# A change to a kernel

A Trainium2 kernel in raw Bass for eight cores. Each change is traced through the code before it is run; then its result is given, and at the end why.

## The inputs

From the reference program:

~~~python
kernel_name = 'mk_dlrm_tower_d1_rec_r8_9b49f5'
~~~

The reference program's inputs, by name, type and shape, before any split over the cores:

~~~text
dense_ctx: float32 [1024, 16]
ids: int32 [1024, 39]
tbl_0: float32 [1250, 16]
tbl_1: float32 [12500, 16]
tbl_2: float32 [1250, 16]
tbl_3: float32 [125000, 16]
tbl_4: float32 [12500, 16]
tbl_5: float32 [1000, 16]
tbl_6: float32 [12500, 16]
tbl_7: float32 [125000, 16]
tbl_8: float32 [1250, 16]
tbl_9: float32 [125000, 16]
tbl_10: float32 [1000, 16]
tbl_11: float32 [12500, 16]
tbl_12: float32 [1000, 16]
tbl_13: float32 [1250, 16]
tbl_14: float32 [125000, 16]
tbl_15: float32 [1250, 16]
tbl_16: float32 [12500, 16]
tbl_17: float32 [1000, 16]
tbl_18: float32 [125000, 16]
tbl_19: float32 [1250, 16]
tbl_20: float32 [1000, 16]
tbl_21: float32 [125000, 16]
tbl_22: float32 [125000, 16]
tbl_23: float32 [1000, 16]
tbl_24: float32 [125000, 16]
tbl_25: float32 [1000, 16]
tbl_26: float32 [12500, 16]
tbl_27: float32 [125000, 16]
tbl_28: float32 [125000, 16]
tbl_29: float32 [1000, 16]
tbl_30: float32 [12500, 16]
tbl_31: float32 [125000, 16]
tbl_32: float32 [1000, 16]
tbl_33: float32 [125000, 16]
tbl_34: float32 [12500, 16]
tbl_35: float32 [125000, 16]
tbl_36: float32 [12500, 16]
tbl_37: float32 [125000, 16]
tbl_38: float32 [1000, 16]
W_top1: float32 [400, 512]
b_top1: float32 [512]
W_top2: float32 [512, 256]
b_top2: float32 [256]
W_top3: float32 [256, 1]
L0_rec_f0: float32 [1521, 128]
L0_rec_f1: float32 [4992, 128]
L0_rec_f2: float32 [4992, 128]
~~~

## The kernel

This version passes the check below. Parts that the changes do not touch are left out, as marked.

~~~python
from contextlib import ExitStack
import concourse.bass as bass
from concourse import mybir
ALU = mybir.AluOpType
ACT = mybir.ActivationFunctionType
AX = mybir.AxisListType
F32 = mybir.dt.float32
F32R = mybir.dt.float32r
I32 = mybir.dt.int32
CORES = 8
BATCH = 1024
ROWS = BATCH // CORES
P = 128
F = 39
D = 16
M = 128
CR = P // D
CHUNKS = ROWS // CR
BLOCKS = [[0], [1]] + [[c, c + 1] for c in range(2, CHUNKS - 2, 2)] + [[CHUNKS - 2], [CHUNKS - 1]]
NB = len(BLOCKS)
WIDEST = 2 * P
HID1, HID2 = 512, 256
H1T, H2T = HID1 // P, HID2 // P
SH = 3
L0 = 7
XP = F + 1
KR = SH * XP
COPIES = -(-(KR + SH * (L0 - 1)) // F)
PARTS = ((0, 3), (3, 6), (6, 7))
NP = len(PARTS)
FIELDS_AT_ONCE = {1: 13, 2: 8}
GATHERS = [-(-F // FIELDS_AT_ONCE[len(b)]) for b in BLOCKS]
GATHERS_BEFORE = 15
GATHERS_IN = [4, 3, 5, 5, 5, 5, 0, 0, 0, 0]
assert GATHERS_BEFORE + sum(GATHERS_IN) == sum(GATHERS) and len(GATHERS_IN) == NB
GATHER0 = [sum(GATHERS[:b]) for b in range(NB)]
ONCHIP = 2
IDS_FIRST = GATHER0[ONCHIP]
FG = FIELDS_AT_ONCE[1]
FU = 4
GROUPS = -(-F // FU)
UNITS = [(b, c, g) for b in range(NB) for g in range(GROUPS) for c in BLOCKS[b]]
UNIT0 = [sum(GROUPS * len(x) for x in BLOCKS[:b]) for b in range(NB)]
UR = 5
PR = 8
AR = 2
W1_PIECES = [(0, 8), (8, 16), (16, 24), (24, 32), (32, 36), (36, F)]
HALF = P // 2
HR = CR // 2
WARM_FIRST, WARM_SECOND, WARM_NEXT, WARM_LAST = 10, 1, 1, 2
W1_BY_POOL = {12: (4, 5)}
LATE_FROM, LATE_AT_ONCE = 5, 3
def fields_of(g):
    return min(FU, F - FU * g)
ALONE = {0: (1, 3, 5, 6, 8), 1: (1, 3, 5, 7, 9), CHUNKS - 2: (3, 5, 7, 8, 9), CHUNKS - 1: (3, 5, 7, 8)}
def on_vector(c, g):
    if g == 0:
        return False
    if c in ALONE:
        return g in ALONE[c]
    return c % 2 == 0
VECTOR = [u for u in UNITS if on_vector(*u[1:])]
VECTOR_OF = {c: [u for u in VECTOR if u[1] == c] for c in range(CHUNKS)}
SUMMED = [c for c in range(CHUNKS) if VECTOR_OF[c]]
SEEDS = [u for u in UNITS if u[1] in SUMMED and u[2] == 0]
POOLED = [u for u in UNITS if u not in VECTOR and u not in SEEDS]
POOLED_OF = {c: [u for u in POOLED if u[1] == c] for c in range(CHUNKS)}
BY_POOL = [c for c in range(CHUNKS) if POOLED_OF[c]]
LAST = CHUNKS - 1
MIXED = [c for c in BY_POOL if c in SUMMED]
JOINED = [c for c in MIXED if c < 2]
FOLDED = [c for c in BY_POOL if c not in MIXED or c in JOINED]
BY_VECTOR = [c for c in SUMMED if c not in JOINED]
MERGE_GROUPS = (4,)
MERGED = {(b, c, g): (b, c, g + 1) for b in range(2, NB) for c in BLOCKS[b][1:] for g in MERGE_GROUPS}
SUMMANDS_OF = {c: [u for u in POOLED_OF[c] if u not in MERGED and u != UNITS[-1]] for c in range(CHUNKS)}
ADDED = [u for u in POOLED if u in SUMMANDS_OF[u[1]][1:]]
def weighed(u, fields=None):
    at = VECTOR.index(u)
    return sum(fields_of(v[2]) for v in VECTOR[:at]) + (fields_of(u[2]) if fields is None else fields)
def additions(u):
    mine = SUMMANDS_OF[u[1]]
    return ADDED.index(mine[1] if u == mine[0] else u) + 1
def merges(b):
    return [u for u in MERGED if u[0] == b]
def width(b):
    return P * len(BLOCKS[b])
def row0(b):
    return CR * BLOCKS[b][0]
def gather_rows(b, i):
    at = FIELDS_AT_ONCE[len(BLOCKS[b])]
    return min(at, F - at * i) * CR * len(BLOCKS[b])
PE_TURN, PE_G, PE_L0 = 1, 9.5, (5, 6, 8)
DVE_Z, DVE_M0, DVE_SUMS = (0, 0.5, 1.5), 8, 8.5
POOL_JOIN = 0
ACT_COLS, ACT_M0, ACT_G = 1, 7.5, (9.5, 9.5)
FIRST_TURN, FIRST_ROT, FIRST_M0, FIRST_DIAG = 1, 3, (8, 8), 6
FIRST_SPREAD, FIRST_COLS = 0, 1
FIRST_Z, FIRST_L0 = (3, 3, 4), (6, 7, 8)
W1_AFTER = {1: (2,), 4: (3,)}
ACT_DIAG, MERGE_LATER = 6.5, 3
def place(b, tenths):
    return int(tenths * len(BLOCKS[b]) * GROUPS / 10)
def parts_at(b, tenths, first):
    return [t if b == 0 else place(b, t) for t in (first if b == 0 else tenths)]
def cin_tower(nc, a, out):
    with ExitStack() as ctx:
        def sb(name, shape, dt=F32):
            return ctx.enter_context(nc.sbuf_tensor(name, shape, dt))
        def ps(name, shape):
            return ctx.enter_context(nc.psum_tensor(name, shape, F32))
        def sem(name):
            return ctx.enter_context(nc.semaphore(name))
        w0 = sb("w0", [P, L0, M])
# ... lines 115 to 123 left out
        ident = sb("ident", [P, P])
# ... lines 125 to 130 left out
        field_sel = sb("field_sel", [P, P // CR])
        e_x = sb("e_x", [P, F // FG, P])
        x_wrap = sb("x_wrap", [P, 4 * F])
        x_base = sb("x_base", [P, KR])
        base_sb = sb("base_sb", [P, P])
# ... lines 136 to 139 left out
        x_cols = sb("x_cols", [P, CHUNKS, F])
        prod = sb("prod", [P, PR, FU, M])
        acc_p = sb("acc_p", [P, AR, FU, M])
        half = sb("half", [P, 2, M])
# ... lines 144 to 149 left out
        h1 = sb("h1", [P, H1T, ROWS])
        h2 = sb("h2", [P, H2T, ROWS])
        y = sb("y", [1, ROWS])
        w1_in = g2[:, 0:F]
        w0_swapped = prod[:, 0:2].rearrange("p a f m -> p (a f) m")[:, 0:L0]
        u_ps = ps("u_ps", [P, UR, FU * M])
        m0_ps = ps("m0_ps", [P, 512])
        g_ps = [ps("g_ps_low", [P, 512]), ps("g_ps_high", [P, 512])]
        x_dram = {b: nc.dram_tensor(f"x_block{b}", (COPIES * F, CR * len(BLOCKS[b]), D), F32, kind="Internal").ap()
                  for b in range(ONCHIP, NB)}
        s_ids_first = sem("s_ids_first")
        s_ids = sem("s_ids")
        s_at_row = sem("s_at_row")
        s_ident = sem("s_ident")
        s_sel = sem("s_sel")
        s_e_x = sem("s_e_x")
        s_wrap = sem("s_wrap")
        s_rot = sem("s_rot")
        s_base_sb = sem("s_base_sb")
        s_gather = [sem(f"s_gather{col}") for col in range(sum(GATHERS))]
# ... lines 170 to 172 left out
        s_w0_in = sem("s_w0_in")
        s_masks = sem("s_masks")
        s_w1_in = [sem(f"s_w1_in{p}") for p in range(len(W1_PIECES))]
        s_w0 = sem("s_w0")
# ... lines 177 to 181 left out
        s_cols = sem("s_cols")
        s_z = sem("s_z")
# ... lines 184 to 186 left out
        s_sums0 = sem("s_sums0")
        s_u = sem("s_u")
# ... lines 189 to 213 left out
        LATE = [*((w2[:, lo:hi], a["w2"][:, lo:hi]) for lo, hi in W1_PIECES),
                (wt1[:], a["wt1"]), (wt1_ctx[:], a["wt1_ctx"]), (wt2[:], a["wt2"]),
                (wt3[:], a["wt3"]), (bt1[:], a["bt1"]), (bt2[:], a["bt2"]), (ctx_t[:], a["ctx"])]
        assert len(LATE) <= LATE_AT_ONCE * (NB - LATE_FROM)
        def load_w1(eng, p):
            lo, hi = W1_PIECES[p]
            half = (lo + hi + 1) // 2
            eng.dma_start(w1_in[:, lo:half], a["w1"][:, lo:half]).then_inc(s_w1_in[p], 16)
            eng.dma_start(w1_in[:, half:hi], a["w1"][:, half:hi]).then_inc(s_w1_in[p], 16)
        def load_w0(eng, dst, src):
            half = L0 // 2
            eng.dma_start(dst[0:KR, 0:half], src[:, 0:half]).then_inc(s_w0_in, 16)
            eng.dma_start(dst[0:KR, half:L0], src[:, half:L0]).then_inc(s_w0_in, 16)
        def h1_bank(m):
            return (u_ps[:, (len(UNITS) - UR + m) % UR] if m else m0_ps)[:, 0:ROWS]
        base_ps = m0_ps[:, 2 * P:3 * P]
        def rotated(k0, k1):
            j, at = (0, k0) if k1 <= 3 else (1, k0 - 3)
            return g_ps[j][:, P * at:P * (at + k1 - k0)].rearrange("p (k n) -> p k n", n=P)
        def wait_m1(eng, c):
            if c in BY_VECTOR:
                eng.wait_ge(s_sum, BY_VECTOR.index(c) + 1)
            else:
                eng.wait_ge(s_fold, FOLDED.index(c) + 1)
# ... lines 238 to 247 left out
        def _(sp):
            def store_x(b):
                rows, at = CR * len(BLOCKS[b]), FIELDS_AT_ONCE[len(BLOCKS[b])]
                for i in range(GATHERS[b]):
                    n, col = gather_rows(b, i), GATHER0[b] + i
                    sp.wait_ge(s_gather[col], 16)
                    sp.dma_start(bass.AP(x_dram[b].tensor, at * i * rows * D, [[D, n], [F * rows * D, COPIES], [1, D]]),
                                 emb[0:n, col, :].unsqueeze(1).broadcast_to([n, COPIES, D])).then_inc(s_stored[b], 16)
            def load_x(b):
                sp.wait_ge(s_stored[b], 16 * GATHERS[b])
                if b >= ONCHIP + 2:
                    sp.wait_ge(s_z, NP * (b - 1))
                    sp.wait_ge(s_turned, b - 1)
                n, slot = width(b), b % 2
                k1 = PARTS[0][1]
                for k, done in ((range(0, k1), s_x[b]), (None, s_x[b]), (range(k1, L0), s_x_rest[b])):
                    if k is None:
                        sp.dma_start(x_rot[0:KR, slot, L0, 0:n],
                                     bass.AP(x_dram[b].tensor, 0, [[0, SH], [n, XP], [1, n]])).then_inc(done, 16)
                    else:
                        sp.dma_start(x_rot[0:KR, slot, k.start:k.stop, 0:n],
                                     bass.AP(x_dram[b].tensor, SH * n * k.start, [[n, KR], [SH * n, len(k)], [1, n]]))\
                            .then_inc(done, 16)
            sp.dma_start(ids[:, :, 0:IDS_FIRST], a["ids"][:, :, 0:IDS_FIRST]).then_inc(s_ids_first, 16)
            sp.dma_start(ident[:], a["ident"]).then_inc(s_ident, 16)
            sp.dma_start(mask[:], a["mask"]).then_inc(s_masks, 16)
            sp.dma_start(ids[:, :, IDS_FIRST:], a["ids"][:, :, IDS_FIRST:]).then_inc(s_ids, 16)
            store_x(ONCHIP)
            for b in range(ONCHIP, NB):
                load_x(b)
                if b >= LATE_FROM:
                    for dst, src in LATE[LATE_AT_ONCE * (b - LATE_FROM):LATE_AT_ONCE * (b - LATE_FROM + 1)]:
                        sp.dma_start(dst, src).then_inc(s_late, 16)
                if b + 1 < NB:
                    store_x(b + 1)
            sp.wait_ge(s_y, 1)
            sp.dma_start(out, y[:]).then_inc(s_out, 16)
            sp.wait_ge(s_out, 16)
        @block.gpsimd
        def _(pool):
            def gather(b, i):
                n, col = gather_rows(b, i), GATHER0[b] + i
                nc.gpsimd.indirect_dma_start(
                    emb[0:n, col, :], None, a["tables"],
                    bass.IndirectOffsetOnAxis(ap=at_row[0:n, col:col + 1], axis=0)).then_inc(s_gather[col], 16)
            def add(u):
                b, c, g = u
                n, nth = fields_of(g), SUMMANDS_OF[c].index(u)
                place_in = BY_POOL.index(c)
                slot = place_in % AR
                pool.wait_ge(s_prod, POOLED.index(u) + 1)
                for merged in (v for v in MERGED if MERGED[v] == u):
                    pool.wait_ge(s_merged, list(MERGED).index(merged) + 1)
                if nth == 1:
                    if place_in >= AR:
                        old = BY_POOL[place_in - AR]
                        if old in FOLDED:
                            pool.wait_ge(s_half, FOLDED.index(old) + 1)
                        else:
                            pool.wait_ge(s_join, MIXED.index(old) + 1)
                    before = prod[:, POOLED.index(SUMMANDS_OF[c][0]) % PR, 0:n]
                else:
                    pool.wait_ge(s_add, additions(SUMMANDS_OF[c][nth - 1]))
                    before = acc_p[:, slot, 0:n]
                nc.gpsimd.tensor_tensor(acc_p[:, slot, 0:n], before, prod[:, POOLED.index(u) % PR, 0:n], ALU.add)\
                    .then_inc(s_add, 1)
            def fold(c):
                nth, slot = FOLDED.index(c), BY_POOL.index(c) % AR
                pool.wait_ge(s_add, additions(SUMMANDS_OF[c][-1]))
                if c in JOINED:
                    pool.wait_ge(s_acc, weighed(VECTOR_OF[c][-1]))
                    nc.gpsimd.tensor_tensor(acc_p[:, slot], acc_p[:, slot], acc_v[:, SUMMED.index(c) % AR], ALU.add)\
                        .then_inc(s_join, 1)
                    pool.wait_ge(s_join, MIXED.index(c) + 1)
                if nth > 0:
                    pool.wait_ge(s_fold, nth)
                nc.gpsimd.tensor_tensor(half[:], acc_p[:, slot, 0:2], acc_p[:, slot, 2:4], ALU.add).then_inc(s_half, 1)
                pool.wait_ge(s_half, nth + 1)
                nc.gpsimd.tensor_tensor(m1[:, c], half[:, 0], half[:, 1], ALU.add).then_inc(s_fold, 1)
            def w1_low(p):
                lo, hi = W1_PIECES[p]
                pool.wait_ge(s_w1_hi, p + 1)
                nc.gpsimd.tensor_tensor(w1_lo[:, lo:hi], w1_in[:, lo:hi], w1_hi[:, lo:hi].bitcast(F32),
                                        ALU.subtract).then_inc(s_w1_lo[p], 1)
# ... lines 332 to 342 left out
                gather(*todo.pop(0))
                for p in W1_BY_POOL.get(n, ()):
                    w1_low(p)
            for b in range(NB):
                mine = [u for u in POOLED if u[0] == b]
                for n, u in enumerate(mine):
                    if u in ADDED:
                        add(u)
                    share = GATHERS_IN[b]
                    for _ in range(share * (n + 1) // len(mine) - share * n // len(mine)):
                        gather(*todo.pop(0))
                    if u[1] in FOLDED and u[1] not in JOINED and u == POOLED_OF[u[1]][-1]:
                        fold(u[1])
                    if b > 0 and n == POOL_JOIN:
                        for c in BLOCKS[b - 1]:
                            if c in JOINED:
                                fold(c)
            assert not todo
        @block.scalar
        def _(act):
            def copy(dst, src, **kw):
                return nc.scalar.activation(dst, src, ACT.Copy, **kw)
            def move_cols(b):
                n, c0 = len(BLOCKS[b]), BLOCKS[b][0]
                act.wait_ge(s_turned, b + 1)
                if b < ONCHIP:
                    act.wait_ge(s_wrap, 2 * b + 1)
                copy(x_cols[:, c0:c0 + n, :], m0_ps[:, 0:F * n].rearrange("p (c f) -> p c f", f=F)).then_inc(s_cols, 1)
            def copy_base(b):
                act.wait_ge(s_rot, 3 * b + 1)
                if b > 0:
                    act.wait_ge(s_z, NP * b)
                copy(base_sb[0:KR], base_ps[0:KR]).then_inc(s_base_sb, 1)
            def m0_high(b):
                act.wait_ge(s_l0, b + 1)
                if b >= 2:
                    act.wait_ge(s_u, UNIT0[b - 1])
                copy(m0_hi[:, b % 2, 0:width(b)], m0_ps[:, 0:width(b)]).then_inc(s_m0_hi, 1)
            def move_g(b, j):
                n = len(BLOCKS[b])
                act.wait_ge(s_g, 2 * b + j + 1)
                to = g2[:, :, row0(b):row0(b) + CR * n].rearrange("p f (c j r) -> p c j f r", j=2, r=HR)[:, :, j]
                copy(to, g_ps[j][:, 0:n * (F + 1) * HR].rearrange("p (c f r) -> p c f r", c=n, r=HR))\
                    .then_inc(s_g2, 1)
            def diagonal(b):
                cs = slice(BLOCKS[b][0], BLOCKS[b][-1] + 1)
                act.wait_ge(s_cols, b + 1)
                for r in range(HR):
                    copy(x_diag[:, cs, 0:F, r], x_cols[:, cs, :], scale=mask[:, r:r + 1]).then_inc(s_diag, 1)
            def weigh(u):
                b, c, g = u
                i = UNITS.index(u)
                act.wait_ge(s_cols, b + 1)
                if u in SEEDS:
                    nth = SEEDS.index(u)
                    to, done = acc_v[:, nth % AR], s_seed
                    if nth >= AR:
                        old = SUMMED[nth - AR]
                        if old in JOINED:
                            act.wait_ge(s_join, MIXED.index(old) + 1)
                        else:
                            act.wait_ge(s_sum, BY_VECTOR.index(old) + 1)
                else:
                    nth = POOLED.index(u)
                    to, done = prod[:, nth % PR], s_prod
                    if nth >= PR:
                        if POOLED[nth - PR] in MERGED:
                            act.wait_ge(s_merged, list(MERGED).index(POOLED[nth - PR]) + 1)
                        else:
                            act.wait_ge(s_add, additions(POOLED[nth - PR]))
                act.wait_ge(s_u, i + 1)
                for f in range(fields_of(g)):
                    last = copy(to[:, f], u_ps[:, i % UR, M * f:M * (f + 1)],
                                scale=x_cols[:, c, FU * g + f:FU * g + f + 1])
                last.then_inc(done, 1)
            def w1_high(p):
                lo, hi = W1_PIECES[p]
                act.wait_ge(s_w1_in[p], 32)
                copy(w1_hi[:, lo:hi], w1_in[:, lo:hi]).then_inc(s_w1_hi, 1)
            act.wait_ge(s_ids_first, 16)
            load_w0(act, w0, a["w0"])
            load_w1(act, 0)
            load_w0(act, w0_swapped, a["w0_swapped"])
            for p in range(1, len(W1_PIECES)):
                load_w1(act, p)
            w1_high(0)
            move_cols(0)
            copy_base(0)
            w1_high(1)
            m0_high(0)
            w1_high(2)
            w1_high(3)
            act.wait_ge(s_masks, 16)
            for b in range(NB):
                for n, u in enumerate(x for x in UNITS if x[0] == b):
                    if b + 1 < NB:
                        if n == place(b, ACT_COLS):
                            move_cols(b + 1)
                        if b == 0 and n == FIRST_ROT:
                            copy_base(1)
                        if n == (place(b, ACT_M0) if b > 0 else FIRST_M0[0]):
                            m0_high(b + 1)
                    if n == (FIRST_DIAG if b == 0 else place(b, ACT_DIAG) if b + 1 < NB else 0):
                        diagonal(b)
                    for j in range(2):
                        if 0 < b < NB - 2 and n == place(b, ACT_G[j]):
                            move_g(b - 1, j)
                    if u not in VECTOR:
                        weigh(u)
                    if b == 0 and n == 1:
                        w1_high(4)
                        w1_high(5)
            for b in range(NB - 3, NB):
                for j in range(2):
                    move_g(b, j)
            act.wait_ge(s_late, 16 * len(LATE))
            for m in range(1, H1T, 2):
                act.wait_ge(s_h1_ps, m + 1)
# ... lines 461 to 464 left out
        def _(dve):
            def products(b, p):
                k0, k1 = PARTS[p]
                n, w = KR, width(b)
                if b < ONCHIP:
                    if p < 2:
                        dve.wait_ge(s_rot, 3 * b + p + 2)
                    if p == 0:
                        dve.wait_ge(s_base_sb, b + 1)
                    shifted, base = rotated(k0, k1)[0:n], base_sb[0:n].unsqueeze(1)
                else:
                    if p == 0:
                        dve.wait_ge(s_x[b], 32)
                    if p == 1:
                        dve.wait_ge(s_x_rest[b], 16)
                    shifted, base = x_rot[0:n, b % 2, k0:k1, 0:w], x_rot[0:n, b % 2, L0:L0 + 1, 0:w]
                if b > 0:
                    dve.wait_ge(s_l0, b)
                nc.vector.tensor_tensor(z[0:n, k0:k1, 0:w], shifted, base.broadcast_to([n, k1 - k0, w]), ALU.mult)\
                    .then_inc(s_z, 1)
            def selectors():
                dve.wait_ge(s_ident, 16)
                nc.vector.tensor_reduce(row_sel[:], ident[:].rearrange("p (f r) -> p r f", r=CR), AX.X, ALU.add)\
                    .then_inc(s_sel, 1)
                nc.vector.tensor_reduce(field_sel[:], ident[:].rearrange("p (f r) -> p f r", r=CR), AX.X, ALU.add)\
                    .then_inc(s_sel, 1)
            def spread_rows(b, i):
                n, col = gather_rows(b, i), GATHER0[b] + i
                dve.wait_ge(s_gather[col], 16)
                dve.wait_ge(s_sel, 2)
                if b > 0:
                    dve.wait_ge(s_turned, b)
                nc.vector.tensor_tensor(e_x[0:n, i].rearrange("p (r d) -> p r d", d=D),
                                        emb[0:n, col].unsqueeze(1).broadcast_to([n, CR, D]),
                                        row_sel[0:n].unsqueeze(2).broadcast_to([n, CR, D]), ALU.mult).then_inc(s_e_x, 1)
            def wrap_cols(b):
                dve.wait_ge(s_turned, b + 1)
                if b > 0:
                    dve.wait_ge(s_rot, 3 * b)
                nc.vector.tensor_copy(x_wrap[:].rearrange("p (w f) -> p w f", f=F),
                                      m0_ps[:, 0:F].unsqueeze(1).broadcast_to([P, 4, F])).then_inc(s_wrap, 1)
                dve.wait_ge(s_wrap, 2 * b + 1)
                nc.vector.tensor_copy(x_base[:].rearrange("p (s f) -> p s f", f=XP),
                                      x_wrap[:, 0:XP].unsqueeze(1).broadcast_to([P, SH, XP])).then_inc(s_wrap, 1)
            def m0_low(b):
                w = width(b)
                dve.wait_ge(s_m0_hi, b + 1)
                nc.vector.tensor_tensor(m0_lo[:, b % 2, 0:w], m0_ps[:, 0:w], m0_hi[:, b % 2, 0:w].bitcast(F32),
                                        ALU.subtract).then_inc(s_m0_lo, 1)
            def layer0_sums(b):
                nc.vector.tensor_reduce(sums0[:, row0(b):row0(b) + CR * len(BLOCKS[b])],
                                        m0_ps[:, 0:width(b)].rearrange("p (r d) -> p r d", d=D), AX.X, ALU.add)\
                    .then_inc(s_sums0, 1)
            def weigh(u):
                b, c, g = u
                i, slot = UNITS.index(u), SUMMED.index(c) % AR
                nth = VECTOR_OF[c].index(u)
                dve.wait_ge(s_cols, b + 1)
                if nth == 0:
                    dve.wait_ge(s_seed, SUMMED.index(c) + 1)
                dve.wait_ge(s_u, i + 1)
                for f in range(fields_of(g)):
                    acc = acc_v[:, slot, f]
                    if nth > 0:
                        dve.wait_ge(s_acc, weighed(VECTOR_OF[c][nth - 1], f + 1))
                    nc.vector.scalar_tensor_tensor(acc, u_ps[:, i % UR, M * f:M * (f + 1)],
                                                   x_cols[:, c, FU * g + f:FU * g + f + 1], acc, ALU.mult, ALU.add)\
                        .then_inc(s_acc, 1)
            def merge(u):
                one, other = POOLED.index(u), POOLED.index(MERGED[u])
                dve.wait_ge(s_prod, max(one, other) + 1)
                nc.vector.tensor_tensor(prod[:, other % PR], prod[:, one % PR], prod[:, other % PR], ALU.add)\
                    .then_inc(s_merged, 1)
            def join(c, upto):
                acc = acc_v[:, SUMMED.index(c) % AR]
                dve.wait_ge(s_acc, weighed(VECTOR_OF[c][upto - 1]))
                dve.wait_ge(s_add, additions(SUMMANDS_OF[c][-1]))
                nc.vector.tensor_tensor(acc, acc, acc_p[:, BY_POOL.index(c) % AR], ALU.add).then_inc(s_join, 1)
# ... lines 543 to 548 left out
            def sum_up(c):
                nth, acc = BY_VECTOR.index(c), acc_v[:, SUMMED.index(c) % AR]
                if c == LAST:
                    dve.wait_ge(s_last, 1)
                elif c in MIXED:
                    dve.wait_ge(s_join, MIXED.index(c) + 1)
                else:
                    dve.wait_ge(s_acc, weighed(VECTOR_OF[c][-1]))
                nc.vector.tensor_tensor(acc[:, 0:2], acc[:, 0:2], acc[:, 2:4], ALU.add).then_inc(s_sum_half, 1)
                dve.wait_ge(s_sum_half, nth + 1)
                nc.vector.tensor_tensor(m1[:, c], acc[:, 0], acc[:, 1], ALU.add).then_inc(s_sum, 1)
            def w1_low(p):
                lo, hi = W1_PIECES[p]
                dve.wait_ge(s_w1_hi, p + 1)
                nc.vector.tensor_tensor(w1_lo[:, lo:hi], w1_in[:, lo:hi], w1_hi[:, lo:hi].bitcast(F32),
                                        ALU.subtract).then_inc(s_w1_lo[p], 1)
            selectors()
            dve.wait_ge(s_masks, 16)
            nc.vector.tensor_copy(x_diag[:, :, F, :], mask[:].unsqueeze(1).broadcast_to([P, CHUNKS, HR]))\
                .then_inc(s_mask_field, 1)
            spread_rows(0, 0)
            spread_rows(0, 1)
            spread_rows(0, 2)
            wrap_cols(0)
            w1_low(0)
            dve.wait_ge(s_w0_in, 64)
            nc.vector.tensor_tensor(w0[0:KR], w0[0:KR], w0_swapped[0:KR], ALU.add).then_inc(s_w0, 1)
            for p in range(NP):
                products(0, p)
            w1_low(1)
            m0_low(0)
            layer0_sums(0)
            for b in range(NB):
                for n, u in enumerate(x for x in UNITS if x[0] == b):
                    if b == 0 and n == FIRST_SPREAD:
                        for i in range(GATHERS[1]):
                            spread_rows(1, i)
                    if b == 0 and n == FIRST_COLS:
                        wrap_cols(1)
                    if b + 1 < NB:
                        for p in range(NP):
                            if n == parts_at(b, DVE_Z, FIRST_Z)[p]:
                                products(b + 1, p)
                        if n == (place(b, DVE_M0) if b > 0 else FIRST_M0[1]):
                            m0_low(b + 1)
                        if n == place(b, DVE_SUMS):
                            layer0_sums(b + 1)
                    for merged in merges(b):
                        if n == UNITS.index(MERGED[merged]) - UNIT0[b] + MERGE_LATER:
                            merge(merged)
                    if b == NB - 1 and n == 0:
                        for c in BLOCKS[b - 1]:
                            join(c, len(VECTOR_OF[c]))
                            sum_up(c)
                    for p in W1_AFTER.get(n, ()) if b == 0 else ():
                        w1_low(p)
                    if u in VECTOR:
                        weigh(u)
                        if u[1] in BY_VECTOR and u[1] not in MIXED and u == VECTOR_OF[u[1]][-1]:
# ... lines 608 to 622 left out
        def _(pe):
            def place_cols(b, i):
                n = gather_rows(b, i)
                pe.wait_ge(s_e_x, GATHER0[b] + i + 1)
                if b > 0 and i == 0:
                    pe.wait_ge(s_sums0, b)
                last = nc.tensor.matmul(m0_ps[:, FG * i:FG * (i + 1)], e_x[0:n, i], field_sel[0:n, 0:FG],
                                        start=True, stop=True)
                if i == GATHERS[b] - 1:
                    last.then_inc(s_turned, 1)
            def rotate_x(b):
                pe.wait_ge(s_wrap, 2 * b + 2)
                pe.wait_ge(s_cols, b + 1)
                if b > 0:
                    pe.wait_ge(s_z, NP * b)
                nc.tensor.transpose(base_ps[0:KR], x_base[:], ident[:]).then_inc(s_rot, 1)
                for k in range(L0):
                    last = nc.tensor.transpose(rotated(k, k + 1)[0:KR, 0], x_wrap[:, SH * k:SH * k + KR], ident[:])
                    if k in (2, L0 - 1):
                        last.then_inc(s_rot, 1)
            def turn_x(b):
                pe.wait_ge(s_x[b], 32)
                if b > 0:
                    pe.wait_ge(s_sums0, b)
                for k in range(len(BLOCKS[b])):
                    last = nc.tensor.transpose(m0_ps[:, F * k:F * (k + 1)],
                                               x_rot[0:F, b % 2, L0, P * k:P * (k + 1)], ident[0:F, 0:F])
                last.then_inc(s_turned, 1)
            def layer0(b, p):
                w = width(b)
                if p == 0:
                    pe.wait_ge(s_cols, b + 1)
                    pe.wait_ge(s_w0, 1)
                pe.wait_ge(s_z, NP * b + p + 1)
                for k in range(*PARTS[p]):
                    last = nc.tensor.matmul(m0_ps[:, 0:w], w0[0:KR, k], z[0:KR, k, 0:w],
                                            start=(k == 0), stop=(k == L0 - 1))
                if p == NP - 1:
                    last.then_inc(s_l0, 1)
            def inner_products(i):
                b, c, g = UNITS[i]
                if i == UNIT0[b]:
                    pe.wait_ge(s_m0_hi, b + 1)
                lo, hi = FU * g, FU * g + fields_of(g)
                if b == 0:
                    piece = next(p for p, (f0, f1) in enumerate(W1_PIECES) if hi <= f1)
                    pe.wait_ge(s_w1_lo[piece], 1)
                if i >= UR:
                    wait_bank(pe, i - UR)
                cols = slice(P * BLOCKS[b].index(c), P * (BLOCKS[b].index(c) + 1))
                m_hi, m_lo = m0_hi[:, b % 2, cols], m0_lo[:, b % 2, cols]
                w_hi = w1_hi[:, lo:hi].rearrange("p f m -> p (f m)")
                w_lo = w1_lo[:, lo:hi].rearrange("p f m -> p (f m)")
                bank = u_ps[:, i % UR, 0:(hi - lo) * M]
                nc.tensor.matmul(bank, m_hi, w_hi, start=True, stop=False)
                nc.tensor.matmul(bank, m_hi, w_lo, start=False, stop=False)
                if i == UNIT0[b]:
                    pe.wait_ge(s_m0_lo, b + 1)
                nc.tensor.matmul(bank, m_lo, w_hi, start=False, stop=True).then_inc(s_u, 1)
            def layer2_sums(b):
                pe.wait_ge(s_diag, HR * (b + 1))
                if b == 0:
                    pe.wait_ge(s_mask_field, 1)
                else:
                    pe.wait_ge(s_g2, 2 * b)
                for c in BLOCKS[b]:
                    wait_m1(pe, c)
                n = (F + 1) * HR
                for k, c in enumerate(BLOCKS[b]):
                    for j in range(2):
                        on = slice(HALF * j, HALF * (j + 1))
                        last = nc.tensor.matmul(g_ps[j][:, n * k:n * (k + 1)], m1[on, c],
                                                x_diag[on, c].rearrange("p f r -> p (f r)"), start=True, stop=True)
                        if c == BLOCKS[b][-1]:
                            last.then_inc(s_g, 1)
# ... lines 698 to 703 left out
            def hidden1(m, k, values, w):
                last = nc.tensor.matmul(h1_bank(m), w[:, P * m:P * (m + 1)], values, start=(k == 0), stop=(k == 3))
                if k == 3:
                    last.then_inc(s_h1_ps, 1)
# ... lines 708 to 718 left out
            def output():
# ... lines 720 to 723 left out
                last.then_inc(s_y_ps, 1)
            def keep_warm(n, bank, numbers):
                for _ in range(n):
                    nc.tensor.matmul(bank, ident[:], numbers, start=True, stop=True)
            pe.wait_ge(s_ident, 16)
            keep_warm(WARM_FIRST, u_ps[:, UR - 1, 0:P], ident[:])
            for i in range(GATHERS[0]):
                place_cols(0, i)
            rotate_x(0)
            for p in range(NP):
                layer0(0, p)
            keep_warm(WARM_SECOND, u_ps[:, UR - 1, 0:P], ident[:])
            for b in range(NB):
                for n in range(GROUPS * len(BLOCKS[b])):
                    if b + 1 < NB:
                        if b > 0 and n == place(b, PE_TURN):
                            turn_x(b + 1)
                        if b == 0 and n == FIRST_TURN:
                            for i in range(GATHERS[1]):
                                place_cols(1, i)
                        if b == 0 and n == FIRST_ROT:
                            rotate_x(1)
                        for p in range(NP):
                            if n == parts_at(b, PE_L0, FIRST_L0)[p]:
                                layer0(b + 1, p)
                    if 0 < b < NB - 2 and n == place(b, PE_G):
                        layer2_sums(b - 1)
                    inner_products(UNIT0[b] + n)
            layer2_sums(NB - 3)
            layer2_sums(NB - 2)
            pe.wait_ge(s_late, 16 * len(LATE))
            pe.wait_ge(s_sums0, NB)
            for m in range(H1T):
                if m > 0:
# ... lines 758 to 775 left out
def kernel(**inputs):
# ... lines 777 to 792 left out
    w0 = np.zeros((KR, L0, M), f0.dtype)
    w0_swapped = np.zeros((KR, L0, M), f0.dtype)
# ... lines 795 to 818 left out
    for core in range(CORES):
        mine = slice(ROWS * core, ROWS * (core + 1))
# ... lines 821 to 824 left out
    args = {k[3:]: nc.dram_tensor(k, v.shape, mybir.dt.from_np(v.dtype), kind="ExternalInput").ap()
            for k, v in per_core[0].items()}
    out = nc.dram_tensor("out", (ROWS, 1), F32, kind="ExternalOutput").ap()
# ... lines 828 to 831 left out
~~~

## The check

Each version is built for the chip and then run in the instruction-level simulator with its race detector on. The run must end, and the outputs must be finite and agree with the reference within bounds. A version can fail by a data race, a semaphore race, a deadlock, NaN or inf, wrong values, a read of memory that it has not written, or a refusal by the build. The simulator fills memory that was never written with NaN and refuses most reads of bytes that still belong to an earlier tile. The race detector takes semaphore waits and drains, with what follows from them, as order. Queue order serves between TensorE's matmuls and transposes, except in the row-tile case below; on another engine it does not order a compute instruction's write after an earlier compute instruction's read, whatever the distance. It also counts as data races, when nothing orders them, two engines on one PSUM bank and 32-partition quadrant, reads included; two matmuls from different row tiles of one tiling mode into one bank and quadrant; and two Pool instructions in which different Q7 cores both read or both write the same 16 partitions, the cores being counted from each operand's start partition. A wait on an engine's compute instruction covers its earlier compute instructions. Most reads of SBUF or PSUM bytes last written under another tensor's name are refused, padding included.

## Change 1, to the kernel above

~~~diff
--- before.py
+++ after.py
@@ -30,8 +30,8 @@
 NP = len(PARTS)
 FIELDS_AT_ONCE = {1: 13, 2: 8}
 GATHERS = [-(-F // FIELDS_AT_ONCE[len(b)]) for b in BLOCKS]
-GATHERS_BEFORE = 15
-GATHERS_IN = [4, 3, 5, 5, 5, 5, 0, 0, 0, 0]
+GATHERS_BEFORE = 13
+GATHERS_IN = [0, 4, 7, 6, 6, 6, 0, 0, 0, 0]
 assert GATHERS_BEFORE + sum(GATHERS_IN) == sum(GATHERS) and len(GATHERS_IN) == NB
 GATHER0 = [sum(GATHERS[:b]) for b in range(NB)]
 ONCHIP = 2
@@ -39,16 +39,22 @@
 FG = FIELDS_AT_ONCE[1]
 FU = 4
 GROUPS = -(-F // FU)
-UNITS = [(b, c, g) for b in range(NB) for g in range(GROUPS) for c in BLOCKS[b]]
-UNIT0 = [sum(GROUPS * len(x) for x in BLOCKS[:b]) for b in range(NB)]
+START = [(0, g) for g in range(6)] + [(1, 0), (1, 1), (1, 2), (0, 6), (1, 3), (0, 7), (1, 4), (1, 5), (0, 8),
+                                     (1, 6), (0, 9), (1, 7), (1, 8), (1, 9)]
+UNITS = [(c, c, g) for c, g in START]
+UNITS += [(b, c, g) for b in range(ONCHIP, NB) for g in range(GROUPS) for c in BLOCKS[b]]
+PHASES = range(1, NB)
+UNITS_IN = {b: [u for u in UNITS if max(u[0], 1) == b] for b in PHASES}
+FIRST_UNIT = [min(i for i, u in enumerate(UNITS) if u[0] == b) for b in range(NB)]
+LAST_UNIT = [max(i for i, u in enumerate(UNITS) if u[0] == b) for b in range(NB)]
 UR = 5
 PR = 8
 AR = 2
-W1_PIECES = [(0, 8), (8, 16), (16, 24), (24, 32), (32, 36), (36, F)]
+W1_PIECES = [(0, 8), (8, 16), (16, 20), (20, 24), (24, 28), (28, 32), (32, 36), (36, F)]
 HALF = P // 2
 HR = CR // 2
-WARM_FIRST, WARM_SECOND, WARM_NEXT, WARM_LAST = 10, 1, 1, 2
-W1_BY_POOL = {12: (4, 5)}
+WARM_FIRST, WARM_BETWEEN, WARM_SECOND, WARM_NEXT, WARM_LAST = 6, 2, 1, 1, 2
+W1_BY_POOL = {10: (2, 3), 11: (4, 5), 12: (6, 7)}
 LATE_FROM, LATE_AT_ONCE = 5, 3
 def fields_of(g):
     return min(FU, F - FU * g)
@@ -90,19 +96,19 @@
 def gather_rows(b, i):
     at = FIELDS_AT_ONCE[len(BLOCKS[b])]
     return min(at, F - at * i) * CR * len(BLOCKS[b])
-PE_TURN, PE_G, PE_L0 = 1, 9.5, (5, 6, 8)
-DVE_Z, DVE_M0, DVE_SUMS = (0, 0.5, 1.5), 8, 8.5
+TURN_AT, COLS_AT = {1: 6.5, 2: 5}, {1: 6.5, 2: 5.5}
+Z_AT = {1: (7, 7.5, 8), 2: (5, 5.5, 6.5), 3: (1, 1.5, 2.5)}
+L0_AT = {1: (8, 8.5, 9), 2: (7, 7.5, 8.5)}
+M0_AT, SUMS_AT = {1: (9.5, 9.5), 2: (8.5, 8.5)}, {1: 9.5, 2: 9}
+PE_G, ACT_G, PE_G_FIRST, ACT_G_FIRST = 9.5, (9.5, 9.5), 5, (6, 6.5)
 POOL_JOIN = 0
-ACT_COLS, ACT_M0, ACT_G = 1, 7.5, (9.5, 9.5)
-FIRST_TURN, FIRST_ROT, FIRST_M0, FIRST_DIAG = 1, 3, (8, 8), 6
-FIRST_SPREAD, FIRST_COLS = 0, 1
-FIRST_Z, FIRST_L0 = (3, 3, 4), (6, 7, 8)
-W1_AFTER = {1: (2,), 4: (3,)}
-ACT_DIAG, MERGE_LATER = 6.5, 3
+ACT_DIAG, ACT_DIAG_FIRST, MERGE_LATER = 6.5, (1, 3), 3
+SECOND_PLACE, SECOND_ROT, SECOND_L0, SECOND_Z, SECOND_M0 = 2, 3, 5, 3, 6
+HIGH_AT = {2: (4,), 4: (5,), 8: (6, 7)}
 def place(b, tenths):
-    return int(tenths * len(BLOCKS[b]) * GROUPS / 10)
-def parts_at(b, tenths, first):
-    return [t if b == 0 else place(b, t) for t in (first if b == 0 else tenths)]
+    return int(tenths * len(UNITS_IN[b]) / 10)
+def parts_at(b, table, usual):
+    return [place(b, t) for t in table.get(b, usual)]
 def cin_tower(nc, a, out):
     with ExitStack() as ctx:
         def sb(name, shape, dt=F32):
@@ -150,6 +156,7 @@
         h1 = sb("h1", [P, H1T, ROWS])
         h2 = sb("h2", [P, H2T, ROWS])
         y = sb("y", [1, ROWS])
+        warm = sb("warm", [P, 1])
         w1_in = g2[:, 0:F]
         w0_swapped = prod[:, 0:2].rearrange("p a f m -> p (a f) m")[:, 0:L0]
         u_ps = ps("u_ps", [P, UR, FU * M])
@@ -157,6 +164,7 @@
         g_ps = [ps("g_ps_low", [P, 512]), ps("g_ps_high", [P, 512])]
         x_dram = {b: nc.dram_tensor(f"x_block{b}", (COPIES * F, CR * len(BLOCKS[b]), D), F32, kind="Internal").ap()
                   for b in range(ONCHIP, NB)}
+        s_warm = sem("s_warm")
         s_ids_first = sem("s_ids_first")
         s_ids = sem("s_ids")
         s_at_row = sem("s_at_row")
@@ -217,16 +225,18 @@
         assert len(LATE) <= LATE_AT_ONCE * (NB - LATE_FROM)
         def load_w1(eng, p):
             lo, hi = W1_PIECES[p]
-            half = (lo + hi + 1) // 2
-            eng.dma_start(w1_in[:, lo:half], a["w1"][:, lo:half]).then_inc(s_w1_in[p], 16)
-            eng.dma_start(w1_in[:, half:hi], a["w1"][:, half:hi]).then_inc(s_w1_in[p], 16)
+            for f in range(lo, hi, FU):
+                n = min(FU, hi - f)
+                eng.dma_start(w1_in[:, f:f + n], a["w1"][:, f:f + n]).then_inc(s_w1_in[p], 16)
         def load_w0(eng, dst, src):
             half = L0 // 2
             eng.dma_start(dst[0:KR, 0:half], src[:, 0:half]).then_inc(s_w0_in, 16)
             eng.dma_start(dst[0:KR, half:L0], src[:, half:L0]).then_inc(s_w0_in, 16)
         def h1_bank(m):
             return (u_ps[:, (len(UNITS) - UR + m) % UR] if m else m0_ps)[:, 0:ROWS]
-        base_ps = m0_ps[:, 2 * P:3 * P]
+        cols_ps = [m0_ps[:, 0:F], u_ps[:, UR - 1, 0:F]]
+        base_ps = [m0_ps[:, 2 * P:3 * P], u_ps[:, UR - 1, P:2 * P]]
+        spare_ps = u_ps[:, UR - 2, 0:P]
         def rotated(k0, k1):
             j, at = (0, k0) if k1 <= 3 else (1, k0 - 3)
             return g_ps[j][:, P * at:P * (at + k1 - k0)].rearrange("p (k n) -> p k n", n=P)
@@ -272,6 +282,9 @@
             sp.dma_start(ident[:], a["ident"]).then_inc(s_ident, 16)
             sp.dma_start(mask[:], a["mask"]).then_inc(s_masks, 16)
             sp.dma_start(ids[:, :, IDS_FIRST:], a["ids"][:, :, IDS_FIRST:]).then_inc(s_ids, 16)
+            sp.wait_ge(s_gather[0], 16)
+            for p in range(len(W1_PIECES)):
+                load_w1(sp, p)
             store_x(ONCHIP)
             for b in range(ONCHIP, NB):
                 load_x(b)
@@ -343,20 +356,18 @@
                 gather(*todo.pop(0))
                 for p in W1_BY_POOL.get(n, ()):
                     w1_low(p)
-            for b in range(NB):
-                mine = [u for u in POOLED if u[0] == b]
+            for b in PHASES:
+                mine = [u for u in UNITS_IN[b] if u in POOLED]
                 for n, u in enumerate(mine):
                     if u in ADDED:
                         add(u)
                     share = GATHERS_IN[b]
                     for _ in range(share * (n + 1) // len(mine) - share * n // len(mine)):
                         gather(*todo.pop(0))
-                    if u[1] in FOLDED and u[1] not in JOINED and u == POOLED_OF[u[1]][-1]:
+                    if u[1] in FOLDED and u[1] != 1 and u == POOLED_OF[u[1]][-1]:
                         fold(u[1])
-                    if b > 0 and n == POOL_JOIN:
-                        for c in BLOCKS[b - 1]:
-                            if c in JOINED:
-                                fold(c)
+                    if b == ONCHIP and n == POOL_JOIN:
+                        fold(1)
             assert not todo
         @block.scalar
         def _(act):
@@ -367,16 +378,17 @@
                 act.wait_ge(s_turned, b + 1)
                 if b < ONCHIP:
                     act.wait_ge(s_wrap, 2 * b + 1)
-                copy(x_cols[:, c0:c0 + n, :], m0_ps[:, 0:F * n].rearrange("p (c f) -> p c f", f=F)).then_inc(s_cols, 1)
+                cols = cols_ps[b] if b < ONCHIP else m0_ps[:, 0:F * n]
+                copy(x_cols[:, c0:c0 + n, :], cols.rearrange("p (c f) -> p c f", f=F)).then_inc(s_cols, 1)
             def copy_base(b):
                 act.wait_ge(s_rot, 3 * b + 1)
                 if b > 0:
                     act.wait_ge(s_z, NP * b)
-                copy(base_sb[0:KR], base_ps[0:KR]).then_inc(s_base_sb, 1)
+                copy(base_sb[0:KR], base_ps[b][0:KR]).then_inc(s_base_sb, 1)
             def m0_high(b):
                 act.wait_ge(s_l0, b + 1)
                 if b >= 2:
-                    act.wait_ge(s_u, UNIT0[b - 1])
+                    act.wait_ge(s_u, LAST_UNIT[b - 2] + 1)
                 copy(m0_hi[:, b % 2, 0:width(b)], m0_ps[:, 0:width(b)]).then_inc(s_m0_hi, 1)
             def move_g(b, j):
                 n = len(BLOCKS[b])
@@ -417,41 +429,47 @@
                 last.then_inc(done, 1)
             def w1_high(p):
                 lo, hi = W1_PIECES[p]
-                act.wait_ge(s_w1_in[p], 32)
+                act.wait_ge(s_w1_in[p], 16 * -(-(hi - lo) // FU))
                 copy(w1_hi[:, lo:hi], w1_in[:, lo:hi]).then_inc(s_w1_hi, 1)
-            act.wait_ge(s_ids_first, 16)
             load_w0(act, w0, a["w0"])
-            load_w1(act, 0)
             load_w0(act, w0_swapped, a["w0_swapped"])
-            for p in range(1, len(W1_PIECES)):
-                load_w1(act, p)
-            w1_high(0)
+            act.wait_ge(s_warm, 1)
+            copy(warm[:], warm[:])
             move_cols(0)
             copy_base(0)
+            w1_high(0)
             w1_high(1)
             m0_high(0)
             w1_high(2)
             w1_high(3)
-            act.wait_ge(s_masks, 16)
-            for b in range(NB):
-                for n, u in enumerate(x for x in UNITS if x[0] == b):
+            for b in PHASES:
+                for n, u in enumerate(UNITS_IN[b]):
+                    if b == 1 and n == SECOND_PLACE:
+                        move_cols(1)
+                    for p in HIGH_AT.get(n, ()) if b == 1 else ():
+                        w1_high(p)
+                    if b == 1 and n == SECOND_PLACE:
+                        copy_base(1)
+                    if b == 1 and n == SECOND_M0:
+                        m0_high(1)
                     if b + 1 < NB:
-                        if n == place(b, ACT_COLS):
+                        if n == place(b, COLS_AT.get(b, 1)):
                             move_cols(b + 1)
-                        if b == 0 and n == FIRST_ROT:
-                            copy_base(1)
-                        if n == (place(b, ACT_M0) if b > 0 else FIRST_M0[0]):
+                        if n == place(b, M0_AT.get(b, (7.5, 8))[0]):
                             m0_high(b + 1)
-                    if n == (FIRST_DIAG if b == 0 else place(b, ACT_DIAG) if b + 1 < NB else 0):
+                    for early in range(ONCHIP):
+                        if b == ONCHIP and n == place(b, ACT_DIAG_FIRST[early]):
+                            act.wait_ge(s_masks, 16)
+                            diagonal(early)
+                    if b >= ONCHIP and n == (place(b, ACT_DIAG) if b + 1 < NB else 0):
                         diagonal(b)
                     for j in range(2):
-                        if 0 < b < NB - 2 and n == place(b, ACT_G[j]):
+                        if b == ONCHIP and n == place(b, ACT_G_FIRST[j]):
+                            move_g(0, j)
+                        if ONCHIP <= b < NB - 2 and n == place(b, ACT_G[j]):
                             move_g(b - 1, j)
                     if u not in VECTOR:
                         weigh(u)
-                    if b == 0 and n == 1:
-                        w1_high(4)
-                        w1_high(5)
             for b in range(NB - 3, NB):
                 for j in range(2):
                     move_g(b, j)
@@ -502,7 +520,7 @@
                 if b > 0:
                     dve.wait_ge(s_rot, 3 * b)
                 nc.vector.tensor_copy(x_wrap[:].rearrange("p (w f) -> p w f", f=F),
-                                      m0_ps[:, 0:F].unsqueeze(1).broadcast_to([P, 4, F])).then_inc(s_wrap, 1)
+                                      cols_ps[b].unsqueeze(1).broadcast_to([P, 4, F])).then_inc(s_wrap, 1)
                 dve.wait_ge(s_wrap, 2 * b + 1)
                 nc.vector.tensor_copy(x_base[:].rearrange("p (s f) -> p s f", f=XP),
                                       x_wrap[:, 0:XP].unsqueeze(1).broadcast_to([P, SH, XP])).then_inc(s_wrap, 1)
@@ -562,46 +580,50 @@
                 dve.wait_ge(s_w1_hi, p + 1)
                 nc.vector.tensor_tensor(w1_lo[:, lo:hi], w1_in[:, lo:hi], w1_hi[:, lo:hi].bitcast(F32),
                                         ALU.subtract).then_inc(s_w1_lo[p], 1)
+            nc.vector.memset(warm[:], 0.0).then_inc(s_warm, 1)
             selectors()
             dve.wait_ge(s_masks, 16)
             nc.vector.tensor_copy(x_diag[:, :, F, :], mask[:].unsqueeze(1).broadcast_to([P, CHUNKS, HR]))\
                 .then_inc(s_mask_field, 1)
             spread_rows(0, 0)
             spread_rows(0, 1)
+            dve.wait_ge(s_w0_in, 64)
+            nc.vector.tensor_tensor(w0[0:KR], w0[0:KR], w0_swapped[0:KR], ALU.add).then_inc(s_w0, 1)
             spread_rows(0, 2)
             wrap_cols(0)
-            w1_low(0)
-            dve.wait_ge(s_w0_in, 64)
-            nc.vector.tensor_tensor(w0[0:KR], w0[0:KR], w0_swapped[0:KR], ALU.add).then_inc(s_w0, 1)
             for p in range(NP):
                 products(0, p)
+            w1_low(0)
             w1_low(1)
             m0_low(0)
+            for i in range(GATHERS[1]):
+                spread_rows(1, i)
             layer0_sums(0)
-            for b in range(NB):
-                for n, u in enumerate(x for x in UNITS if x[0] == b):
-                    if b == 0 and n == FIRST_SPREAD:
-                        for i in range(GATHERS[1]):
-                            spread_rows(1, i)
-                    if b == 0 and n == FIRST_COLS:
+            for b in PHASES:
+                for n, u in enumerate(UNITS_IN[b]):
+                    if b == 1 and n == SECOND_PLACE - 1:
                         wrap_cols(1)
+                    if b == 1 and n == SECOND_Z:
+                        for p in range(NP):
+                            products(1, p)
+                    if b == 1 and n == SECOND_M0 - 1:
+                        m0_low(1)
+                        layer0_sums(1)
                     if b + 1 < NB:
                         for p in range(NP):
-                            if n == parts_at(b, DVE_Z, FIRST_Z)[p]:
+                            if n == parts_at(b, Z_AT, (0, 0.5, 1.5))[p]:
                                 products(b + 1, p)
-                        if n == (place(b, DVE_M0) if b > 0 else FIRST_M0[1]):
+                        if n == place(b, M0_AT.get(b, (7.5, 8))[1]):
                             m0_low(b + 1)
-                        if n == place(b, DVE_SUMS):
+                        if n == place(b, SUMS_AT.get(b, 8.5)):
                             layer0_sums(b + 1)
                     for merged in merges(b):
-                        if n == UNITS.index(MERGED[merged]) - UNIT0[b] + MERGE_LATER:
+                        if n == UNITS_IN[b].index(MERGED[merged]) + MERGE_LATER:
                             merge(merged)
                     if b == NB - 1 and n == 0:
                         for c in BLOCKS[b - 1]:
                             join(c, len(VECTOR_OF[c]))
                             sum_up(c)
-                    for p in W1_AFTER.get(n, ()) if b == 0 else ():
-                        w1_low(p)
                     if u in VECTOR:
                         weigh(u)
                         if u[1] in BY_VECTOR and u[1] not in MIXED and u == VECTOR_OF[u[1]][-1]:
@@ -624,9 +646,7 @@
             def place_cols(b, i):
                 n = gather_rows(b, i)
                 pe.wait_ge(s_e_x, GATHER0[b] + i + 1)
-                if b > 0 and i == 0:
-                    pe.wait_ge(s_sums0, b)
-                last = nc.tensor.matmul(m0_ps[:, FG * i:FG * (i + 1)], e_x[0:n, i], field_sel[0:n, 0:FG],
+                last = nc.tensor.matmul(cols_ps[b][:, FG * i:FG * (i + 1)], e_x[0:n, i], field_sel[0:n, 0:FG],
                                         start=True, stop=True)
                 if i == GATHERS[b] - 1:
                     last.then_inc(s_turned, 1)
@@ -635,7 +655,7 @@
                 pe.wait_ge(s_cols, b + 1)
                 if b > 0:
                     pe.wait_ge(s_z, NP * b)
-                nc.tensor.transpose(base_ps[0:KR], x_base[:], ident[:]).then_inc(s_rot, 1)
+                nc.tensor.transpose(base_ps[b][0:KR], x_base[:], ident[:]).then_inc(s_rot, 1)
                 for k in range(L0):
                     last = nc.tensor.transpose(rotated(k, k + 1)[0:KR, 0], x_wrap[:, SH * k:SH * k + KR], ident[:])
                     if k in (2, L0 - 1):
@@ -653,6 +673,8 @@
                 if p == 0:
                     pe.wait_ge(s_cols, b + 1)
                     pe.wait_ge(s_w0, 1)
+                    if b == 1:
+                        pe.wait_ge(s_sums0, 1)
                 pe.wait_ge(s_z, NP * b + p + 1)
                 for k in range(*PARTS[p]):
                     last = nc.tensor.matmul(m0_ps[:, 0:w], w0[0:KR, k], z[0:KR, k, 0:w],
@@ -661,7 +683,7 @@
                     last.then_inc(s_l0, 1)
             def inner_products(i):
                 b, c, g = UNITS[i]
-                if i == UNIT0[b]:
+                if i == FIRST_UNIT[b]:
                     pe.wait_ge(s_m0_hi, b + 1)
                 lo, hi = FU * g, FU * g + fields_of(g)
                 if b == 0:
@@ -676,7 +698,7 @@
                 bank = u_ps[:, i % UR, 0:(hi - lo) * M]
                 nc.tensor.matmul(bank, m_hi, w_hi, start=True, stop=False)
                 nc.tensor.matmul(bank, m_hi, w_lo, start=False, stop=False)
-                if i == UNIT0[b]:
+                if i == FIRST_UNIT[b]:
                     pe.wait_ge(s_m0_lo, b + 1)
                 nc.tensor.matmul(bank, m_lo, w_hi, start=False, stop=True).then_inc(s_u, 1)
             def layer2_sums(b):
@@ -726,29 +748,36 @@
                 for _ in range(n):
                     nc.tensor.matmul(bank, ident[:], numbers, start=True, stop=True)
             pe.wait_ge(s_ident, 16)
-            keep_warm(WARM_FIRST, u_ps[:, UR - 1, 0:P], ident[:])
+            keep_warm(WARM_FIRST, spare_ps, ident[:])
             for i in range(GATHERS[0]):
                 place_cols(0, i)
+                keep_warm(WARM_BETWEEN, spare_ps, ident[:])
             rotate_x(0)
+            keep_warm(WARM_BETWEEN, spare_ps, ident[:])
             for p in range(NP):
                 layer0(0, p)
-            keep_warm(WARM_SECOND, u_ps[:, UR - 1, 0:P], ident[:])
-            for b in range(NB):
-                for n in range(GROUPS * len(BLOCKS[b])):
+            keep_warm(WARM_SECOND, spare_ps, ident[:])
+            for b in PHASES:
+                for n, u in enumerate(UNITS_IN[b]):
+                    if b == 1 and n == SECOND_PLACE:
+                        for i in range(GATHERS[1]):
+                            place_cols(1, i)
+                    if b == 1 and n == SECOND_ROT:
+                        rotate_x(1)
+                    if b == 1 and n == SECOND_L0:
+                        for p in range(NP):
+                            layer0(1, p)
                     if b + 1 < NB:
-                        if b > 0 and n == place(b, PE_TURN):
+                        if n == place(b, TURN_AT.get(b, 1)):
                             turn_x(b + 1)
-                        if b == 0 and n == FIRST_TURN:
-                            for i in range(GATHERS[1]):
-                                place_cols(1, i)
-                        if b == 0 and n == FIRST_ROT:
-                            rotate_x(1)
                         for p in range(NP):
-                            if n == parts_at(b, PE_L0, FIRST_L0)[p]:
+                            if n == parts_at(b, L0_AT, (5, 6, 8))[p]:
                                 layer0(b + 1, p)
-                    if 0 < b < NB - 2 and n == place(b, PE_G):
+                    if b == ONCHIP and n == place(b, PE_G_FIRST):
+                        layer2_sums(0)
+                    if ONCHIP <= b < NB - 2 and n == place(b, PE_G):
                         layer2_sums(b - 1)
-                    inner_products(UNIT0[b] + n)
+                    inner_products(UNITS.index(u))
             layer2_sums(NB - 3)
             layer2_sums(NB - 2)
             pe.wait_ge(s_late, 16 * len(LATE))
~~~

### Trace

1. The diff in order, no judgement.
- `GATHERS_BEFORE` 13, and `GATHERS_IN` moved to phases 1..5.
- `START` interleaves the units of blocks 0 and 1. `PHASES` merges both blocks into phase 1, with `FIRST_UNIT` and `LAST_UNIT` replacing `UNIT0`.
- `W1_PIECES` becomes eight pieces, and pool takes low parts 2..7.
- The placement constants are renamed or retimed.
- `warm` and `s_warm` are new.
- `load_w1` moves from ACT to SP, in pieces of four fields.
- `cols_ps` and `base_ps` become lists. Block 1's entries lie in `u_ps[:, UR - 1]`, and `spare_ps` is `u_ps[:, UR - 2]`.
- Pool folds chunk 0 in phase 1 and chunk 1 in phase 2.
- ACT, DVE and PE loops are rewritten around phase 1. `place_cols` loses its `s_sums0` wait, and `layer0(1, 0)` gains one.

2. Counts. `BLOCKS` has two single blocks, six double ones and two single ones, so `NB` = 10. `GATHERS` sums to 3+3+6·5+3+3 = 42, and 13 + (4+7+6+6+6) = 42. The assertion holds. Pool's opening loop is partly left out; 13 opening gathers would give n = 0..12, which includes keys 10, 11 and 12.

3. Does every w1 low part arrive before its reader? Only block 0 waits: `if b == 0: ... pe.wait_ge(s_w1_lo[piece], 1)`. The unit order is 0-5 = (0,0..5), 6-8 = (1,0..2), 9 = (0,6), 10 = (1,3), 11 = (0,7), 12 = (1,4), 13 = (1,5), 14 = (0,8), 15 = (1,6), 16 = (0,9), 17-19 = (1,7..9). Each (1,g) follows (0,g) on PE, so the earlier wait covers it. Group 4 ends at field 20, which is piece 2; group 9 is piece 7. This closes.

4. `w1_high` waits `16 * -(-(hi - lo) // FU)`: 32 for the eight-field pieces and 16 for the rest. `load_w1` makes two and one DMAs respectively. The ACT order is 0,1,2,3 and then `HIGH_AT` gives 4, 5, 6, 7, so `s_w1_hi >= p + 1` names the right piece.

5. `warm`: DVE's memset writes it and increments `s_warm`; ACT waits for 1, then copies it in place. Initialised and ordered.

6. Does ACT overwrite `w0_swapped` (`prod` slots 0 and 1) too early? The first pooled unit is 2, and ACT waits `s_u >= 3`. PE reached that only after `layer0` waited `s_w0 >= 1`, which DVE's addition increments after reading. Closed.

7. Does phase 1 deadlock at its start? PE does units 0 and 1, then `place_cols(1, i)` at n = 2. These wait for `s_e_x` 4..6, supplied by `spread_rows(1, i)` ahead of DVE's loop. DVE at n = 1 waits `s_turned >= 2`, which needs PE units 0 and 1 and then `place_cols(1, i)`; DVE's inputs to those units (`m0_low(0)`, `w1_low(0)`) were given before the loop. ACT `move_cols(1)` at n = 2 waits `s_wrap >= 3` from that DVE step. PE `rotate_x(1)` at n = 3 waits `s_wrap >= 4` and `s_cols >= 2`. None of these closes a cycle.

8. Is u_ps bank 4 free while block 1 borrows it? `cols_ps[1] = u_ps[:, 4, 0:39]` and `base_ps[1] = u_ps[:, 4, 128:256]`. The unit using that bank is index 4, since `bank = u_ps[:, i % UR, 0:(hi - lo) * M]` with i = 4 gives bank 4, columns 0..511. Warming uses bank 3, which nothing reads before unit 3 overwrites it.

9. Readers of `cols_ps[1]`: DVE `wrap_cols(1)` (first copy, `s_wrap` 3) and ACT `move_cols(1)` (`s_cols` 2). `rotate_x(1)` waits for both on PE before its first transpose into bank 4. Those two reads are closed before unit 4.

10. The reader of `base_ps[1]` is ACT `copy_base(1)`: `act.wait_ge(s_rot, 4)`, `act.wait_ge(s_z, 3)`, then `copy(base_sb[0:KR], base_ps[b][0:KR]).then_inc(s_base_sb, 1)`. It stands at ACT n = 2, after `move_cols(1)` and `w1_high(4)`. The increment goes to `s_base_sb`, whose only printed waiter is DVE `products(1, 0)`, which then increments `s_z`.

11. What does PE wait for between `rotate_x(1)` and unit 4? At n = 3 it issues eight transposes, then `inner_products(3)`, which waits for `s_w1_lo[1]`. At n = 4 no printed branch fires: `SECOND_L0` is 5, `turn_x(2)` is at int(6.5·20/10) = 13, and `layer0(2)` starts at 16. Then `inner_products(4)` runs.

12. Its waits: `if i == FIRST_UNIT[b]` is false (0 and 6 are the first units). `piece` = 2, so it waits `s_w1_lo[2] >= 1`. `if i >= UR` is 4 >= 5, false, so the partly hidden `wait_bank` is not called at all. The matmul with `start=True` then writes columns 0..511 of bank 4.

13. Could `s_w1_lo[2]` imply that the copy has finished? Pool's `w1_low(2)` waits `s_w1_hi >= 3`, which ACT reaches with `w1_high(2)`, ahead of its unit loop and so ahead of `copy_base(1)`. Even piece 4's increment precedes `copy_base(1)`. That path gives nothing.

14. Could `s_z` give it? `layer0(1, 0)` waits `s_z >= 4`, which needs `products(1, 0)` and hence `s_base_sb >= 2`. That would order the copy, but it stands at n = 5, one unit after unit 4. `rotate_x(1)` waits only `s_z >= 3`, which are block 0's products. So unit 4's write and ACT's read of `base_ps[1]` have no path between them.

15. Same bytes (columns 128..255, partitions 0..119), same bank and quadrants, two engines. The PSUM page of the Trainium skill says TensorE writing while ScalarE reads one bank and quadrant is a collision. If unit 4 lands first, `base_sb` receives products instead of the transposed base. If the copy is quicker, the write still follows a read that nothing orders.

16. The remaining places. `m0_high` for b = 2 waits `LAST_UNIT[0] + 1` = 17, past block 0's last unit, so reuse of `m0_hi` slot 0 is covered. `layer0(1, 0)` waits `s_sums0 >= 1` before overwriting `m0_ps`. Phase 1 has exactly eight pooled units, so no `prod` slot is reused there. `move_g(0, j)` overwrites `w1_in` after PE has waited for every `s_w1_lo`. No earlier failure shows.

17. Weighing: the unordered pair of `copy_base(1)` on ACT and unit 4's matmul on PE exists on every schedule, as no printed wait links them, and the skipped `wait_bank` cannot help. No deadlock or refusal was found before it. The forecast is a data race in u_ps bank 4.

Verdict before the run: it fails with a data race (chance of passing: 4 in 100).

### Result

The version failed with a data race.

~~~text
PsumBankConflict: PSUM bank conflict (core 0): Activation READ(u_ps) and the earlier PE WRITE(u_ps) both use PSUM bank 4, partitions 0-31, and nothing orders them: the earlier instruction is PE instruction #59 and engine Activation is only synchronized with PE instructions through #46.
Prior Instruction I-2330 :  PE Matmult out=[dt.float32@u_ps_set+2048:[[2560, 128], [1, 512]]] in=[dt.float32r@w1_hi_set+2048:[[4992, 128], [1, 512]], dt.float32r@m0_lo_set:[[512, 128], [1, 128]]] start_tensor_calc=False stop_tensor_calc=True tile_size=(128, 128) tile_position=(0, 0)  update:S[s_u]++1
Current Instruction I-612 : ACT Activation wait:S[s_z]>=3 out=[dt.float32@base_sb_set:[[128, 120], [1, 128]]] in=[dt.float32@u_ps_set+2176:[[2560, 120], [1, 128]], 0, 1, 0] func=ActivationFunctionType.Copy  update:S[s_base_sb]++1
~~~

## Trying a fix

Step 14 found it: PE #59 is unit 4's closing matmul into bank 4, and ACT's read at u_ps+2176 is `copy_base(1)`, synchronized with PE only through #46. Unit 4 must wait for `s_base_sb` 2; moving `layer0(1, 0)` would retime more.

~~~diff
--- before.py
+++ after.py
@@ -690,4 +690,6 @@
                     piece = next(p for p, (f0, f1) in enumerate(W1_PIECES) if hi <= f1)
                     pe.wait_ge(s_w1_lo[piece], 1)
+                if i == UR - 1:
+                    pe.wait_ge(s_base_sb, 2)
                 if i >= UR:
                     wait_bank(pe, i - UR)
~~~

The second `s_base_sb` increment comes from `copy_base(1)`, so PE overwrites bank 4 only after that read. ACT needs the first transpose of `rotate_x(1)`, `s_z` 3 and `w1_high(4)` for it, all available before unit 4, so no cycle forms. Unit 5's `layer0(1, 0)` already depends on the same copy. The remaining risk is a fault in left-out lines or in the rewritten phases that this race hid. Chance of passing: 85 in 100.

The patched version passed the check.

The run confirms that the new wait closes the race and adds no deadlock; it was in the simulator, not on a chip. The patch cures the fault. It gives up the overlap of unit 4's matmuls with `copy_base(1)` and keeps the rest of the change. The same wait could stand at the end of `rotate_x(1)`, where it would also hold unit 3; that place was not run.

## Why change 1 failed

The deciding rule is on the PSUM page: TensorE writing while ScalarE reads one bank and quadrant is a collision. In the passing kernel the base lay in `m0_ps`, and the next matmul into that bank, in `layer0(1, 0)`, waits for `s_z` >= 4, which `products(1, 0)` gives only after `s_base_sb` >= 2. A chip can be harmed: an error, or a base overwritten by products (not run).

The trace in hindsight. The forecast before the first run was right, and by the real cause. Steps 10 to 14 decided it: the `s_base_sb` increment reaches PE only through `layer0(1, 0)` at n = 5. Recounted and holding: 42 gathers, the unit order, eight pooled units in phase 1, 17 for `LAST_UNIT[0] + 1`, and places 13 and 16. Step 2 put a condition on Pool's opening loop, which is partly left out. The patched version's pass settles, for the simulator, that the step 7 start does not deadlock and that step 16's places raise no further fault.

To carry over. When a temporary moves into a PSUM bank of a ring whose first trip skips its bank wait, list every reader of the temporary and check that the ring's first write to that bank is ordered after each of them, by a wait of its own or through other waits, and not only after the readers before the last transpose into it.
